# A change to a kernel

A Trainium2 kernel in raw Bass. Each change is traced through the code before it is run; then its result is given, and at the end why.

## The inputs

The reference program's inputs, by name, type and shape:

~~~text
x: float32 [12500, 32]
src: int32 [412500]
dst: int32 [412500]
edge_type_86: int32 [412500]
L0_gnn_attn_w: float32 [64]
L1_gnn_weight: float32 [16, 32, 32]
L1_gnn_w_comp: float32 [86, 16]
L1_gnn_self_loop_weight: float32 [32, 32]
L1_gnn_A1_w: float32 [32, 32]
L1_gnn_A1_b: float32 [32]
L1_gnn_A2_w: float32 [32, 32]
L1_gnn_A2_b: float32 [32]
L1_gnn_rel_emb: float32 [86, 32]
~~~

## The kernel

This version passes the check below. Parts that the changes do not touch are left out, as marked.

~~~python
from contextlib import ExitStack
import concourse.bass as bass
from concourse import mybir
fp32 = mybir.dt.float32
bf16 = mybir.dt.bfloat16
u32 = mybir.dt.uint32
ALU = mybir.AluOpType
ACT = mybir.ActivationFunctionType
AX = mybir.AxisListType
P = 128
N, D, E = 12500, 32, 412500
RELS, BASES = 86, 16
J = 98
NP = P * J
K = 62
GROUPS = 52
T = K * GROUPS
EP = P * T
EB = 512
NEB = EP // EB
SB = 14
SH = SB // 2
PAIRS = GROUPS // 2
F0 = D + 2
W0 = D + 3
RP = RELS // 2
HD = D // 2
W1 = D + 1 + HD
CN = 2 * D + RELS
JC = 2 * GROUPS
CHUNKS = 7
TB = 3
JQ = J // CHUNKS
WC = RELS * D + CN
PB = 512 // D
BIG = 1.0e38
FAR = 4.0e6
SLOPE = 0.01
EPS = 1e-5
assert E <= EP and T * (P - 1) < E and N <= NP and EP % EB == 0 and J % SB == 0
class Order:
    def __init__(self, engine, sem):
        self.engine, self.sem, self.base, self.count, self.per = engine, sem, 0, 0, None
    def done(self, ins):
        ins.then_inc(self.sem, 1)
        self.count += 1
        self.engine.wait_ge(self.sem, self.base + self.count)
    def enter(self, iteration, per):
        self.start, self.per = self.count, per
        self.base, self.count = self.start + iteration * per, 0
    def leave(self, iterations):
        assert self.count == self.per, (self.count, self.per)
        self.base, self.count = 0, self.start + iterations * self.per
def build(nc, x, src, dst, etype, attn_w, weight, w_comp, self_w, a1_w, a1_b, a2_w, a2_b, rel_emb, out):
    def dram(name, shape, dt=fp32):
        return nc.dram_tensor(name, shape, dt, kind="Internal").ap()
    src_d = dram("src_padded", (EP, 1), u32)
    row_d = dram("row_of_edge", (EP, 1), u32)
# ... lines 59 to 61 left out
    end_d = dram("end_of_node", (1 + NP,))
    feat0_d = dram("layer0_rows", (NP, F0))
    sdst_d = dram("dst_scores", (NP, 1))
    z0_d = dram("dst_score_at_starts", (EP, 1))
# ... lines 66 to 71 left out
    with ExitStack() as ctx:
        def sb(name, shape, dt=fp32):
            return ctx.enter_context(nc.sbuf_tensor(name, shape, dt))
        def sem(name):
            return ctx.enter_context(nc.semaphore(name))
        cont = sb("same_dst_as_before", [P, T])
        sdst_e = sb("dst_score_of_edge", [P, JC * D])
        curr = sdst_e[:, :].rearrange("p (j c) -> p j c", c=D)
        xt = sb("x_nodes", [P, J, D])
        h = sb("h_nodes", [P, J, D])
        agg = sb("aggregate_nodes", [P, J, W0])
        yhat = agg[:, :, :].rearrange("p j c -> p (j c)")[:, 0:J * D].rearrange("p (j c) -> p j c", c=D)
        zeros = sb("zeros", [P, K * D // 2])
        wall = sb("weights", [D + 1, WC])
        wlow = sb("weights_low", [D + 1, WC], bf16)
        wa = sb("weights_a", [P, WC], bf16)
        wb = sb("weights_b", [P, WC], bf16)
# ... lines 89 to 93 left out
        rel_t = sb("rel_emb_t", [D, RELS])
        a1b = sb("a1_and_bias", [D, D + 1])
# ... lines 96 to 99 left out
        nid = sb("node_id", [P, J])
# ... lines 101 to 103 left out
        end = sb("end", [P, J])
# ... lines 105 to 108 left out
        scat = sb("start_index", [P, J], u32)
        last = sb("last_edge_index", [P, J], u32)
        srclast = sb("src_of_last_edge", [P, J], u32)
        idx = sb("edge_row_index", [P, 2, K], u32)
        one = sb("chunk_scalars", [P, 16])
        first_u = sb("first_dst_index", [P, 1], u32)
        cedge_u = sb("first_segment_end_index", [P, 1], u32)
# ... lines 116 to 123 left out
        AW = 25800
        arena = sb("arena", [P, AW])
        def view(at, shape, dt=None):
            n = 1
            for s in shape:
                n *= s
            assert at + n <= AW
            v = arena[:, at:at + n]
            if dt is not None:
                v = v.bitcast(dt)
                shape = shape[:-1] + [shape[-1] * (2 if dt == bf16 else 1)]
            if len(shape) == 2:
                v = v.rearrange("p (a b) -> p a b", b=shape[1])
            if len(shape) == 3:
                v = v.rearrange("p (a b c) -> p a b c", b=shape[1], c=shape[2])
            return v
        place_at = [0]
        def take(shape, dt=None):
            v = view(place_at[0], shape, dt)
            n = 1
            for size in shape:
                n *= size
            place_at[0] += n
            return v
        srci, eti, dsti, dstf = (view(i * T, [T], dt) for i, dt in enumerate((u32, u32, u32, None)))
        samples = view(4 * T, [NEB])
        junk = sdst_e[:, 0:T]
        blocks = view(4 * T + NEB, [SB, EB])
        par = view(4 * T + NEB, [T, 2])
        rowi = eti
        z0 = view(0, [T])
        place_at[0] = 0
        g0 = view(4 * T + NEB + SB * EB, [2, K, F0])
        r0 = take([K, W0])
        r0t = take([D + 1, K + 1])
        x0x = take([D + 1, K + 1])
        e0 = take([K])
        el0 = take([K])
        neg0 = take([K])
        tm0 = take([K])
        d0 = take([2 * K])
# ... lines 165 to 189 left out
        ct1 = take([2 * P])
        cn1 = take([P])
        ps = ctx.enter_context(nc.psum_tensor("ps", [P, 8, 512], fp32))
        b0t = ps[:, 0:5, :].rearrange("p b c -> p (b c)")[:, 0:(D + 1) * (K + 1)].rearrange(
            "p (c k) -> p c k", k=K + 1)
        x0b = ps[:, 5, 0:K]
        sdp = ps[:, 6, 0:K]
        neg0p, slope0 = (ps[:, 7, i * K:(i + 1) * K] for i in range(2))
        m0 = ps[:, 7, 2 * K:4 * K + 2].rearrange("p (a k) -> p a k", a=2)
# ... lines 199 to 205 left out
        s_w = sem("s_w")
        s_pool_init = sem("s_pool_init")
        s_set = sem("s_set")
        s_v = sem("s_v")
# ... lines 210 to 213 left out
        s_samples = sem("s_samples")
        s_row = sem("s_row")
        s_index_d = sem("s_index_d")
        s_kblk = sem("s_kblk")
        s_blk = [sem(f"s_blk{i}") for i in range(2)]
        s_blk_used = sem("s_blk_used")
        s_end = sem("s_end")
        s_end_d = sem("s_end_d")
        s_start = sem("s_start")
# ... lines 223 to 225 left out
        s_sq = sem("s_sq")
        s_sdst = sem("s_sdst")
        s_sdst_d = sem("s_sdst_d")
        s_feat0 = sem("s_feat0")
        s_feat0_d = sem("s_feat0_d")
        s_zero_d = sem("s_zero_d")
        s_zero1_d = sem("s_zero1_d")
        s_z0_d = sem("s_z0_d")
        s_z0 = sem("s_z0")
        s_y0init = sem("s_y0init")
        s_idx0 = [sem(f"s_idx0_{i}") for i in range(2)]
        s_g0 = [sem(f"s_g0_{i}") for i in range(2)]
        s_g0_free = sem("s_g0_free")
        s_d0 = sem("s_d0")
        s_x0 = sem("s_x0")
        s_sde = sem("s_sde")
        s_sdp = sem("s_sdp")
        s_scan0 = sem("s_scan0")
        s_r0 = sem("s_r0")
        s_r0_d = [sem(f"s_r0_d{i}") for i in range(2)]
        s_r0_free = sem("s_r0_free")
        s_cin = sem("s_cin")
        s_ct = sem("s_ct")
# ... lines 249 to 258 left out
        s_wparts = sem("s_wparts")
# ... lines 260 to 266 left out
        s_wrel = sem("s_wrel")
# ... lines 268 to 300 left out
        SEG = -(-J // CHUNKS // TB) * TB
        SEGS = [SEG] * (CHUNKS - 1) + [J - SEG * (CHUNKS - 1)]
# ... lines 303 to 306 left out
        def edges(ap, lo, hi):
            return ap[lo * T:hi * T].rearrange("(p t) -> p t", t=T)
        def nodes(ap, lo, hi):
            return ap[lo * J:hi * J, :].rearrange("(p j) c -> p j c", j=J)
        def flat(ap):
            return ap.rearrange("p c k -> p (c k)")
        def by_edge(ap):
            return ap[:, :, 1:K + 1].rearrange("p c k -> p k c")
        def spread(ap, shape):
            return ap.unsqueeze(len(ap.shape)).to_broadcast(shape)
        block = ctx.enter_context(nc.Block())
        @block.sync
        def _(sp):
# ... lines 320 to 332 left out
            src_c = src_d.rearrange("(p t) c -> p (t c)", t=T)
            sp.dma_start(src_c, srci).then_inc(s_src_d, 16)
            sp.wait_ge(s_src_d, 16)
            for b in range(2):
                sp.dma_start(idx[:, b, :], src_c[:, b * K:(b + 1) * K]).then_inc(s_idx0[b], 16)
            sp.wait_ge(s_feat0, 1)
            sp.dma_start(feat0_d.rearrange("(p j) c -> p j c", j=J), agg[:, :, 0:F0]).then_inc(s_feat0_d, 16)
            sp.wait_ge(s_sdst, 1)
            sp.dma_start(sdst_d.rearrange("(p j) c -> p (j c)", j=J), small[:, :]).then_inc(s_sdst_d, 16)
            sp.wait_ge(s_dstf, 1)
# ... lines 343 to 345 left out
            sp.dma_start(prev[1:P, :], dst_chunks[0:P - 1, T - 1:T],
                         allow_slow_non_contiguous=True).then_inc(s_prev, 16)
            sp.dma_start(last_d.rearrange("(k c) -> k c", c=1),
                         dst_d.rearrange("(k e) c -> k (e c)", e=EB)[:, EB - 1:EB],
                         allow_slow_non_contiguous=True).then_inc(s_last_d, 16)
            sp.wait_ge(s_last_d, 16)
            sp.dma_start(samples, last_d.partition_broadcast(P)).then_inc(s_samples, 16)
            sp.wait_ge(s_set, 2)
            sp.dma_start(basis.rearrange("b (i o) -> b i o", o=D), weight).then_inc(s_w, 16)
            sp.dma_start(comp_t[:, :], w_comp.rearrange("r b -> b r"), allow_slow_non_contiguous=True)\
                .then_inc(s_w, 16)
            sp.dma_start(rel_t[:, :], rel_emb.rearrange("r a -> a r"), allow_slow_non_contiguous=True) \
                .then_inc(s_w, 16)
            sp.dma_start(a1b[:, 0:D], a1_w).then_inc(s_w, 16)
            sp.dma_start(a1b[:, D:D + 1], a1_b.rearrange("(a b) -> a b", b=1)).then_inc(s_w, 16)
            sp.dma_start(wself[:, :], self_w).then_inc(s_w, 16)
            for i, (w, bias) in enumerate(((a1_w, a1_b), (a2_w, a2_b))):
                at = RELS * D + i * D
                sp.dma_start(wall[0:D, at:at + D], w.rearrange("o i -> i o"), allow_slow_non_contiguous=True) \
                    .then_inc(s_w, 16)
                sp.dma_start(wall[D:D + 1, at:at + D], bias.rearrange("(a b) -> a b", a=1)).then_inc(s_w, 16)
            quarter = T // 4
            for i in range(4):
                sp.dma_start(z0_d.rearrange("(p t) c -> p (t c)", t=T)[:, i * quarter:(i + 1) * quarter],
                             zeros[:, 0:quarter]).then_inc(s_zero_d, 16)
            sp.wait_ge(s_row, 1)
            sp.dma_start(row_d.rearrange("(p t) c -> p (t c)", t=T), rowi).then_inc(s_index_d, 16)
            sp.dma_start(odd_d.rearrange("(p t) c -> p t c", t=T), par).then_inc(s_index_d, 16)
            sp.dma_start(end_d[0:1].rearrange("(a b) -> a b", a=1), zeros[0:1, 0:1]).then_inc(s_end_d, 16)
            sp.wait_ge(s_wparts, 1)
            high, middle, low = wa, wb, wlow
            for i, part in enumerate((high, middle, low)):
                sp.dma_start(wbias[i:i + 1, :], part[D:D + 1, RELS * D:WC]).then_inc(s_wplaced, 16)
            sp.wait_ge(s_wplaced, 48)
            for to, parts in ((wa, (middle, low, high)), (wb, (low, high, middle))):
                for i, part in enumerate(parts):
                    sp.dma_start(to[(i + 1) * D:(i + 2) * D, :], part[0:D, :]).then_inc(s_wplaced, 16)
            sp.wait_ge(s_end, 1)
            sp.dma_start(end_d[1:1 + NP].rearrange("(p j) -> p j", j=J), end[:, :]).then_inc(s_end_d, 16)
            sp.wait_ge(s_end_d, 32)
            sp.dma_start(start[:, :], end_d[0:NP].rearrange("(p j) -> p j", j=J)).then_inc(s_start, 16)
            row_c = row_d.rearrange("(p t) c -> p (t c)", t=T)
            sp.wait_ge(s_z0_d, 16 * J)
            sp.dma_start(z0, z0_d.rearrange("(p t) c -> p (t c)", t=T)).then_inc(s_z0, 16)
            z1_h = z1_d.rearrange("(p k t) c -> p k (t c)", p=P, t=K // 2)
            r0_c = r0_d.rearrange("(p t) c -> p t c", t=T)
            def store0(b, g, turn):
                sp.wait_ge(s_r0, g + 1)
                sp.dma_start(r0_c[:, bass.ds(g * K, K), :], r0).then_inc(s_r0_d[b], 16)
                sp.wait_ge(s_r0_d[b], 16 * turn)
                sp.sem_inc(s_r0_free, 1)
                sp.dma_start(z1_h[:, bass.ds(g * 2, 2), :], zeros[:, :].unsqueeze(1).to_broadcast([P, 2, K * D // 2])) \
                    .then_inc(s_zero1_d, 16)
            with sp.Fori(0, PAIRS - 1) as it:
                for b in range(2):
                    store0(b, 2 * it + b, it + 1)
                    sp.dma_start(idx[:, b, :], src_c[:, bass.ds((2 * it + b + 2) * K, K)]).then_inc(s_idx0[b], 16)
            for b in range(2):
                store0(b, GROUPS - 2 + b, PAIRS)
            for b in range(2):
                sp.wait_ge(s_g0[b], 16 * K * PAIRS)
                sp.dma_start(idx[:, b, :], row_c[:, b * K:(b + 1) * K]).then_inc(s_idx1[b], 16)
            t_j = table_d.rearrange("(p j r) c -> p j (r c)", j=J, r=RP)
            def store_table(b, n):
                sp.wait_ge(s_ev_act, 6 * n + 12)
                sp.wait_ge(s_ev_dve, 4 * n + 8)
                sp.dma_start(t_j[:, bass.ds(n, 1), :].rearrange("p a c -> p (a c)"),
                             tb[:, b, :, :].rearrange("p r c -> p (r c)")).then_inc(s_tb[b], 16)
# ... lines 414 to 428 left out
            def load1(at):
                sp.dma_start(z1, z1_c[:, bass.ds(at, K), :]).then_inc(s_z1, 16)
            def load_odd(b, at):
                sp.dma_start(odd[:, b, :], odd_c[:, bass.ds(at * 2, 2 * K)]).then_inc(s_odd[b], 16)
            def store1(b, g, turn):
                sp.wait_ge(s_r1, g + 1)
                sp.dma_start(r1_c[:, bass.ds(g * K, K), :], r1).then_inc(s_r1_d[b], 16)
                sp.wait_ge(s_r1_d[b], 16 * turn)
                sp.sem_inc(s_r1_free, 1)
# ... lines 438 to 465 left out
            sp.wait_ge(s_out_d, stores * 16)
            sp.wait_ge(s_zero1_d, 16 * GROUPS)
            sp.wait_ge(s_feat0_d, 16)
            sp.wait_ge(s_sdst_d, 16)
            sp.wait_ge(s_h1_d, 16)
# ... lines 471 to 473 left out
        def _(pool):
            def gather(tile, table, index, done):
                pool.indirect_dma_start(tile, None, table, bass.IndirectOffsetOnAxis(ap=index, axis=0)) \
                    .then_inc(done, 16)
# ... lines 478 to 481 left out
            pool.affine_select(out=ident[:, :], in_=ident[:, :], compare_op=ALU.not_equal, fill=1.0,
                               base=0, pattern=[[-1, P]], channel_multiplier=1).then_inc(s_pool_init, 1)
            pool.wait_ge(s_feat0_d, 16)
            for b in range(2):
                pool.wait_ge(s_idx0[b], 16)
                for k in range(K):
                    gather(g0[:, b, k, :], feat0_d, idx[:, b, k:k + 1], s_g0[b])
            pool.wait_ge(s_kblk, 1)
            pool.wait_ge(s_dst_d, 16)
            pool.wait_ge(s_index_d, 32)
            dst_b = dst_d.rearrange("(k e) c -> k (e c)", e=EB)
            for j in range(J):
                if j % SH == 0 and j >= SB:
                    pool.wait_ge(s_blk_used, j // SH - 1)
                gather(blocks[:, j % SB, :], dst_b, kblk[:, j:j + 1], s_blk[j // SH % 2])
            pool.wait_ge(s_nodeidx, 1)
            pool.wait_ge(s_zero_d, 64)
            pool.wait_ge(s_sdst_d, 16)
            gather(y0init, sdst_d, first_u[:, 0:1], s_y0init)
            for j in range(J):
                pool.indirect_dma_start(z0_d, bass.IndirectOffsetOnAxis(ap=scat[:, j:j + 1], axis=0),
                                        small[:, j:j + 1], None, bounds_check=EP - 1, oob_is_err=False) \
                    .then_inc(s_z0_d, 16)
            with pool.Fori(1, PAIRS) as it:
                for b in range(2):
                    pool.wait_ge(s_idx0[b], 16 * (it + 1))
                    pool.wait_ge(s_g0_free, 2 * it + b - 1)
                    pool.nop(nofuse=True)
                    for k in range(K):
                        gather(g0[:, b, k, :], feat0_d, idx[:, b, k:k + 1], s_g0[b])
            def fix(rows, width, all_stored, turn):
                pool.wait_ge(all_stored, GROUPS + 1)
                gather(crow[:, 0:width], rows, cedge_u[:, 0:1], s_crow)
                pool.wait_ge(s_cfix, turn)
                pool.indirect_dma_start(rows, bass.IndirectOffsetOnAxis(ap=cedge_u[:, 0:1], axis=0),
                                        cfix[:, 0:width], None).then_inc(s_cfix_d, 16)
                pool.wait_ge(s_cfix_d, 16 * turn)
            fix(r0_d, W0, s_r0_free, 1)
            for j in range(J):
                gather(agg[:, j, :], r0_d, last[:, j:j + 1], s_agg0[j // JQ])
            pool.wait_ge(s_zero1_d, 16 * GROUPS)
            for j in range(J):
                if j == SEG * (CHUNKS - 2):
# ... lines 525 to 544 left out
        @block.scalar
        def _(act):
            act.wait_ge(s_sqrt_in, 1)
            act.activation(curr[:, 0:J, :], agg[:, :, 0:D], ACT.Square).then_inc(s_sq, 1)
            act.wait_ge(s_sqrt_in, 2)
            act.activation(rstd[:, :], small[:, :], ACT.Sqrt).then_inc(s_sqrt, 1)
            act.wait_ge(s_pool_init, 4)
            act.activation(identb[:, :], ident[:, :], ACT.Copy).then_inc(s_identb, 1)
            act.wait_ge(s_wps, 1)
            per = 5
            for q in range(0, D, per):
                n = min(per, D - q)
                act.activation(wall[0:D, 0:RELS * D].rearrange("i (r o) -> i o r", o=D)[:, q:q + n, :],
                               ps[0:D, q // per, 0:n * RELS].rearrange("i (o r) -> i o r", r=RELS),
                               ACT.Copy).then_inc(s_wrel, 1)
            act.activation(wall[:, RELS * D + 2 * D:WC], ps[0:D + 1, 7, 0:RELS], ACT.Copy).then_inc(s_wrel, 1)
            act.wait_ge(s_sde, 1)
            act.activation(sdp, sdst_e[:, 0:K], ACT.Copy).then_inc(s_sdp, 1)
            def soft0(g, b, more):
                act.wait_ge(s_d0, g + 1)
                act.activation(x0b, d0[:, K:2 * K], ACT.Exp)
                act.activation(x0x[:, :, 1:K + 1], d0[:, 0:K].unsqueeze(1).to_broadcast([P, D + 1, K]), ACT.Exp) \
                    .then_inc(s_x0, 1)
                if more:
                    act.activation(sdp, sdst_e[:, bass.ds((g + 1) * K, K)], ACT.Copy).then_inc(s_sdp, 1)
                act.wait_ge(s_r0_free, g + 1)
                act.activation(r0[:, :, D + 2], idx[:, b, :], ACT.Copy)
                act.activation(r0[:, :, D + 1], m0[:, b, 1:K + 1], ACT.Copy)
                act.wait_ge(s_scan0, g + 1)
                act.activation(r0[:, :, 0:D + 1], by_edge(r0t), ACT.Copy).then_inc(s_r0, 1)
            with act.Fori(0, PAIRS - 1) as it:
                for b in range(2):
                    soft0(2 * it + b, b, True)
            soft0(GROUPS - 2, 0, True)
            soft0(GROUPS - 1, 1, False)
            act.wait_ge(s_cd, 1)
            act.activation(cd[0:D + 1, :], cd[0:D + 1, :], ACT.Exp).then_inc(s_cx, 1)
            act.wait_ge(s_ce, 1)
            act.activation(one[:, 9:11], one[:, 9:11], ACT.Exp).then_inc(s_cex, 1)
            def root(c):
                at = slice(c * JQ, (c + 1) * JQ)
                act.wait_ge(s_sqrt_in, 3 + c)
                act.activation(rstd[:, at], small[:, at], ACT.Sqrt).then_inc(s_sqrt, 1)
# ... lines 588 to 590 left out
            def take_transposed(b):
                act.activation(hT[:, b, :], ps[:, 7, 0:2 * P], ACT.Copy).then_inc(s_hT, 1)
            act.wait_ge(s_tp, 1)
            take_transposed(0)
# ... lines 595 to 621 left out
            def pair(b, turn):
                act.wait_ge(s_odd[b], 16 * turn)
                act.activation(oddp[b], odd[:, b, :], ACT.Copy)
            def y_starts(g):
                act.activation(contx[:, :, 1:K + 1], cont[:, bass.ds(g * K, K)].unsqueeze(1).to_broadcast([P, D, K]),
                               ACT.Copy)
                act.activation(zp[:, :, 0], ylast[:, :], ACT.Copy)
                act.wait_ge(s_z1, 16 * (g + 1))
                act.activation(by_edge(zp), z1, ACT.Copy).then_inc(s_zp, 1)
            def edges1(g, b, turn):
# ... lines 632 to 643 left out
                act.activation(curr[:, bass.ds(2 * g, 2), :].rearrange("p a c -> p (a c)"),
                               ps[:, 7, 2 * P:2 * P + 2 * D], ACT.Copy).then_inc(s_curr, 1)
                act.wait_ge(s_scan1, g + 1)
                if turn is not None:
                    y_starts(g + 1)
                act.wait_ge(s_r1_free, g + 1)
                act.activation(r1, by_edge(r1t), ACT.Copy).then_inc(s_r1, 1)
            act.wait_ge(s_yl, 1)
            pair(0, 1)
# ... lines 653 to 658 left out
        @block.tensor
        def _(pe):
            pe.wait_ge(s_w, 160)
            bas = basis.rearrange("b (i o) -> b i o", o=D)
            for q in range(D):
                nc.tensor.matmul(ps[0:D, q // 5, q % 5 * RELS:(q % 5 + 1) * RELS], bas[:, :, q], comp_t[:, :],
                                 start=True, stop=True)
            nc.tensor.matmul(ps[0:D + 1, 7, 0:RELS], a1b[:, :], rel_t[:, :], start=True, stop=True) \
                .then_inc(s_wps, 1)
            pe.wait_ge(s_pool_init, 4)
            pe.wait_ge(s_wrel, 8)
            pe.wait_ge(s_cin, 1)
            for i in range(3):
                ins = nc.tensor.transpose(ps[0:D + 1, 0, i * P:(i + 1) * P], cin[:, i, :], ident[:, :])
            ins.then_inc(s_ct, 1)
            pe.wait_ge(s_cback, 1)
            nc.tensor.transpose(ps[:, 1, 0:D + 1], cn[0:D + 1, :], ident[0:D + 1, 0:D + 1])
            nc.tensor.transpose(ps[:, 1, D + 1:2 * D + 2], cy[0:D + 1, :], ident[0:D + 1, 0:D + 1]) \
                .then_inc(s_cb, 1)
            pe.wait_ge(s_h1, 1)
            pe.wait_ge(s_identb, 1)
            pe.wait_ge(s_wplaced, 9 * 16)
            def transpose_slot(n):
                parts = hsp[:, bass.ds(n, 1), :].rearrange("p a c -> p (a c)")
                for i in range(2):
                    ins = nc.tensor.matmul(ps[:, 7, i * P:(i + 1) * P], parts[:, i * P:(i + 1) * P], identb[:, :],
                                           start=True, stop=True)
                ins.then_inc(s_tp, 1)
            transpose_slot(0)
            pe.nop(nofuse=True).then_inc(s_pnode, 1)
# ... lines 689 to 715 left out
            with pe.Fori(0, GROUPS) as g:
# ... lines 717 to 721 left out
                for i in range(2):
                    ins = nc.tensor.matmul(ps[:, 7, 2 * P + i * D:2 * P + (i + 1) * D], cT[0:D, i, :], wself[:, :],
                                           start=True, stop=True)
                ins.then_inc(s_cmm, 1)
            pe.wait_ge(s_cin, 2)
            for i in range(2):
                ins = nc.tensor.transpose(ps[0:D, 0, i * P:(i + 1) * P], cin[:, i, 0:D], ident[:, :])
            ins.then_inc(s_ct, 1)
            pe.wait_ge(s_cback, 2)
            nc.tensor.transpose(ps[:, 1, 0:D], cn1[0:D, :], ident[0:D, 0:D]).then_inc(s_cb, 1)
        @block.vector
        def _(v):
# ... lines 734 to 739 left out
            v.memset(prev, -1.0)
            v.memset(dsti[:, pad:T], NP - 1).then_inc(s_set, 1)
            v.memset(zeros[:, :], 0.0)
            v.memset(ones3[:, :], 1.0)
            v.memset(wall[D:D + 1, 0:RELS * D], 0.0).then_inc(s_set, 1)
            v.memset(agg[:, :, D:D + 1], 1.0)
            v.wait_ge(s_pool_init, 2)
            v.tensor_copy(nid[:, :], nid_u[:, :])
            done(v.tensor_copy(cbase, cbase_u[:, :]))
            roots = [0]
            def layer_norm(at, count, xc, sq, to, square=None):
                sm, wide = small[:, at], [P, count, D]
                done(v.tensor_reduce(sm, xt[:, at, :], AX.X, ALU.add))
                done(v.tensor_scalar(sm, sm, -1.0 / D, None, ALU.mult))
                if square is None:
                    done(v.tensor_tensor(xc, xt[:, at, :], spread(sm, wide), ALU.add))
                    done(v.tensor_tensor(sq, xc, xc, ALU.mult))
                else:
                    v.tensor_tensor(xc, xt[:, at, :], spread(sm, wide), ALU.add).then_inc(s_sqrt_in, 1)
                    v.wait_ge(square, 1)
                done(v.tensor_reduce(sm, sq, AX.X, ALU.add))
                v.tensor_scalar(sm, sm, 1.0 / D, EPS, ALU.mult, ALU.add).then_inc(s_sqrt_in, 1)
                roots[0] += 1
                v.wait_ge(s_sqrt, roots[0])
                done(v.reciprocal(sm, rstd[:, at]))
                return v.scalar_tensor_tensor(out=to, in0=xc, scalar=0.0, in1=spread(sm, wide), op0=ALU.max,
                                              op1=ALU.mult)
            v.wait_ge(s_x, 5 * 16)
            sq0, h0 = curr[:, 0:J, :], agg[:, :, 0:D]
            done(layer_norm(slice(0, J), J, h0, sq0, h0, s_sq))
            def weighted(half):
                w = wattn[:, half * D:(half + 1) * D].unsqueeze(1).to_broadcast([P, J, D])
                done(v.tensor_tensor(sq0, h0, w, ALU.mult))
            weighted(0)
            v.tensor_reduce(agg[:, :, D + 1], sq0, AX.X, ALU.add).then_inc(s_feat0, 1)
            v.wait_ge(s_feat0, 1)
            weighted(1)
            v.tensor_reduce(small[:, :], sq0, AX.X, ALU.add).then_inc(s_sdst, 1)
            v.wait_ge(s_sdst, 1)
            v.wait_ge(s_in, 12 * 16)
            v.tensor_copy(dstf, dsti).then_inc(s_dstf, 1)
            v.wait_ge(s_dstf, 1)
            v.wait_ge(s_src_d, 16)
            hrow = junk.bitcast(u32)
            done(v.tensor_scalar(hrow, eti, 1, None, ALU.logical_shift_right))
            done(v.scalar_tensor_tensor(out=par[:, :, 1], in0=hrow, scalar=-2.0, in1=eti, op0=ALU.mult, op1=ALU.add))
            done(v.scalar_tensor_tensor(out=rowi, in0=srci, scalar=float(RP), in1=hrow, op0=ALU.mult, op1=ALU.add))
            v.tensor_scalar(par[:, :, 0], par[:, :, 1], -1.0, 1.0, ALU.mult, ALU.add).then_inc(s_row, 1)
            v.wait_ge(s_samples, 16)
            for j in range(J):
                done(v.tensor_scalar(junk[:, 0:NEB], samples, nid[:, j:j + 1], None, ALU.is_le, ALU.add,
                                     accum_out=kcnt[:, j:j + 1]))
            done(v.tensor_scalar(kcnt[:, :], kcnt[:, :], float(NEB - 1), None, ALU.min))
            v.tensor_copy(kblk[:, :], kcnt[:, :]).then_inc(s_kblk, 1)
            v.tensor_copy(first_u[:, :], dsti[:, 0:1])
            v.tensor_tensor(cont[:, 1:T], dstf[:, 1:T], dstf[:, 0:T - 1], ALU.is_equal)
            done(v.tensor_scalar(junk, dstf, dstf[:, 0:1], None, ALU.is_equal, ALU.add, accum_out=cnt))
            v.wait_ge(s_prev, 16)
            done(v.tensor_tensor(cont[:, 0:1], dstf[:, 0:1], prev, ALU.is_equal))
            v.tensor_scalar(full, cnt, float(T), None, ALU.is_equal)
            done(v.tensor_tensor(cedge, cbase, cnt, ALU.add))
            v.tensor_tensor(thr, full, cont[:, 0:1], ALU.mult)
            done(v.tensor_scalar(cedge_u[:, :], cedge, -1.0, None, ALU.add))
            v.wait_ge(s_w, 160)
            v.wait_ge(s_wrel, 8)
            rest = junk[0:D + 1, 0:WC]
            done(v.tensor_copy(wa[0:D + 1, :], wall[:, :]))
            done(v.tensor_tensor(rest, wall[:, :], wa[0:D + 1, :], ALU.subtract))
            done(v.tensor_copy(wb[0:D + 1, :], rest))
            done(v.tensor_tensor(rest, rest, wb[0:D + 1, :], ALU.subtract))
            v.tensor_copy(wlow[:, :], rest).then_inc(s_wparts, 1)
            v.wait_ge(s_wparts, 1)
            for q in range(J // SH):
                v.wait_ge(s_blk[q % 2], 16 * SH * (q // 2 + 1))
                for i in range(SH):
                    j = q * SH + i
                    ins = v.tensor_scalar(junk[:, 0:EB], blocks[:, j % SB, :], nid[:, j:j + 1], None, ALU.is_le,
                                          ALU.add, accum_out=ccnt[:, j:j + 1])
                    if i < SH - 1:
                        done(ins)
                ins.then_inc(s_blk_used, 1)
                v.wait_ge(s_blk_used, q + 1)
            v.scalar_tensor_tensor(out=end[:, :], in0=kcnt[:, :], scalar=float(EB), in1=ccnt[:, :], op0=ALU.mult,
                                   op1=ALU.add).then_inc(s_end, 1)
            v.wait_ge(s_start, 16)
            done(v.tensor_tensor(nonempty[:, :], start[:, :], end[:, :], ALU.is_lt))
            done(v.tensor_scalar(kcnt[:, :], nonempty[:, :], -FAR, FAR, ALU.mult, ALU.add))
            v.tensor_tensor(scat[:, :], start[:, :], kcnt[:, :], ALU.add)
            v.tensor_scalar(last[:, :], end[:, :], -1.0, 0.0, ALU.add, ALU.max).then_inc(s_nodeidx, 1)
            v.wait_ge(s_z0, 16)
            v.wait_ge(s_y0init, 16)
            v.wait_ge(s_nodeidx, 1)
            v.tensor_tensor_scan(sdst_e[:, 0:T], cont[:, :], z0, y0init, ALU.mult, ALU.add).then_inc(s_sde, 1)
            v.wait_ge(s_sde, 1)
            v.memset(m0[:, 1, K:K + 1], -BIG).then_inc(s_g0_free, 2)
            v.memset(x0x[:, :, 0:1], 0.0)
            v.memset(r0t[:, :, K:K + 1], 0.0).then_inc(s_r0_free, 1)
            v.wait_ge(s_r0_free, 1)
            with v.Fori(0, PAIRS) as it:
                order.enter(it, 14)
                for b in range(2):
                    g = 2 * it + b
                    at = bass.ds(g * K, K)
                    done(v.tensor_scalar(neg0p, cont[:, at], BIG, -BIG, ALU.mult, ALU.add))
                    v.tensor_copy(neg0, neg0p)
                    v.tensor_copy(b0t[:, :, 0], r0t[:, :, K])
                    v.wait_ge(s_sdp, g + 1)
                    v.wait_ge(s_g0[b], 16 * K * (it + 1))
                    done(v.tensor_tensor(e0, g0[:, b, :, D + 1], sdp, ALU.add))
                    done(v.tensor_scalar(slope0, e0, SLOPE, None, ALU.mult))
                    done(v.tensor_tensor(el0, slope0, e0, ALU.max))
                    v.tensor_copy(m0[:, b, 0:1], m0[:, 1 - b, K:K + 1])
                    done(v.tensor_tensor_scan(m0[:, b, 1:K + 1], neg0p, el0, m0[:, 1 - b, K:K + 1], ALU.add, ALU.max))
                    v.tensor_tensor(d0[:, K:2 * K], el0, m0[:, b, 1:K + 1], ALU.subtract)
                    done(v.tensor_tensor(tm0, m0[:, b, 0:K], neg0, ALU.add))
                    done(v.tensor_tensor(d0[:, 0:K], tm0, m0[:, b, 1:K + 1], ALU.subtract))
                    v.nop(nofuse=True).then_inc(s_d0, 1)
                    v.wait_ge(s_x0, g + 1)
                    v.tensor_tensor(by_edge(b0t), g0[:, b, :, 0:D + 1], spread(x0b, [P, K, D + 1]), ALU.mult) \
                        .then_inc(s_g0_free, 1)
                    v.wait_ge(s_g0_free, g + 3)
                    v.tensor_tensor_scan(flat(r0t), flat(x0x), flat(b0t), 0.0, ALU.mult, ALU.add).then_inc(s_scan0, 1)
                    v.wait_ge(s_scan0, g + 1)
                    v.wait_ge(s_r0, g + 1)
                order.leave(PAIRS)
            F, C = D + 1, P - 1
            v.tensor_copy(cin[:, 0, :], r0t[:, :, K])
            v.tensor_copy(cin[:, 1, :], m0[:, 1, K:K + 1].to_broadcast([P, F]))
# ... lines 868 to 877 left out
            v.tensor_tensor(cd[0:F, 0:C], cf[0:F, 0:C], cy[0:F, 1:P], ALU.subtract)
            v.tensor_tensor(cd[0:F, P:P + C], maxs, cy[0:F, 1:P], ALU.subtract).then_inc(s_cd, 1)
            v.wait_ge(s_cx, 1)
            done(v.tensor_tensor(cf[0:F, 0:C], sums, cd[0:F, P:P + C], ALU.mult))
# ... lines 882 to 909 left out
                def place(first, count, part):
                    return v.tensor_copy(blocks8[:, :, first:first + count, :],
                                         part.unsqueeze(2).to_broadcast([P, JQ, count, D]))
# ... lines 913 to 922 left out
            def slot(n, b):
                v.wait_ge(s_tb_free, n + 1)
                for q in (1, 3, 5):
                    rels = min(PB, RELS - q * PB)
                    v.wait_ge(s_pbank, 6 * n + q + 1)
                    v.tensor_copy(tb[:, b, q * PB:q * PB + rels, 0:D],
                                  ps[:, q, 0:rels * D].rearrange("p (r c) -> p r c", c=D)).then_inc(s_ev_dve, 1)
                v.wait_ge(s_ev_act, 6 * n + 10)
                v.tensor_copy(tb[:, b, :, D + 1:W1].rearrange("p (r a) c -> p r a c", a=2),
                              xs[:, b, :].rearrange("p (a c) -> p a c", a=2).unsqueeze(1)
                              .to_broadcast([P, RP, 2, HD])).then_inc(s_ev_dve, 1)
# ... lines 934 to 995 left out
INPUTS = ["x", "src", "dst", "edge_type_86", "L0_gnn_attn_w", "L1_gnn_weight", "L1_gnn_w_comp",
          "L1_gnn_self_loop_weight", "L1_gnn_A1_w", "L1_gnn_A1_b", "L1_gnn_A2_w", "L1_gnn_A2_b", "L1_gnn_rel_emb"]
def kernel(**inputs):
# ... lines 999 to 1003 left out
    for name in INPUTS:
        a = np.ascontiguousarray(inputs[name])
        arrays[f"in_{name}"] = a
        args.append(nc.dram_tensor(f"in_{name}", a.shape, mybir.dt.from_np(a.dtype), kind="ExternalInput").ap())
    args.append(nc.dram_tensor("out_0", (N, D), fp32, kind="ExternalOutput").ap())
# ... lines 1009 to 1012 left out
~~~

## The check

Each version is built for the chip and then run in the instruction-level simulator with its race detector on. The run must end, and the outputs must be finite and agree with the reference within bounds. A version can fail by a data race, a semaphore race, a deadlock, NaN or inf, wrong values, a read of memory that it has not written, or a refusal by the build. The simulator fills memory that was never written with NaN and refuses most reads of bytes that still belong to an earlier tile.

## Change 1, to the kernel above

~~~diff
--- before.py
+++ after.py
@@ -21,6 +21,8 @@
 SB = 14
 SH = SB // 2
 PAIRS = GROUPS // 2
+NB = 4
+QUADS = GROUPS // NB
 F0 = D + 2
 W0 = D + 3
 RP = RELS // 2
@@ -109,7 +111,7 @@
         scat = sb("start_index", [P, J], u32)
         last = sb("last_edge_index", [P, J], u32)
         srclast = sb("src_of_last_edge", [P, J], u32)
-        idx = sb("edge_row_index", [P, 2, K], u32)
+        idx = sb("edge_row_index", [P, NB, K], u32)
         one = sb("chunk_scalars", [P, 16])
         first_u = sb("first_dst_index", [P, 1], u32)
         cedge_u = sb("first_segment_end_index", [P, 1], u32)
@@ -148,12 +150,14 @@
         srci, eti, dsti, dstf = (view(i * T, [T], dt) for i, dt in enumerate((u32, u32, u32, None)))
         samples = view(4 * T, [NEB])
         junk = sdst_e[:, 0:T]
-        blocks = view(4 * T + NEB, [SB, EB])
+        blocks = view(0, [SB, EB])
         par = view(4 * T + NEB, [T, 2])
         rowi = eti
         z0 = view(0, [T])
         place_at[0] = 0
-        g0 = view(4 * T + NEB + SB * EB, [2, K, F0])
+        g0_from_top = view(AW - NB * K * F0, [NB, K, F0])
+        g0 = [g0_from_top[:, NB - 1 - b, :, :] for b in range(NB)]
+        feat0 = agg[:, :, :].rearrange("p j c -> p (j c)")[:, 0:J * F0].rearrange("p (j c) -> p j c", c=F0)
         r0 = take([K, W0])
         r0t = take([D + 1, K + 1])
         x0x = take([D + 1, K + 1])
@@ -190,6 +194,8 @@
         ct1 = take([2 * P])
         cn1 = take([P])
         ps = ctx.enter_context(nc.psum_tensor("ps", [P, 8, 512], fp32))
+        counted = ps[:, 6:8, :].rearrange("p b c -> p (b c)")[:, 0:NEB]
+        nidp = ps[:, 7, 512 - J:512]
         b0t = ps[:, 0:5, :].rearrange("p b c -> p (b c)")[:, 0:(D + 1) * (K + 1)].rearrange(
             "p (c k) -> p c k", k=K + 1)
         x0b = ps[:, 5, 0:K]
@@ -233,8 +239,8 @@
         s_z0_d = sem("s_z0_d")
         s_z0 = sem("s_z0")
         s_y0init = sem("s_y0init")
-        s_idx0 = [sem(f"s_idx0_{i}") for i in range(2)]
-        s_g0 = [sem(f"s_g0_{i}") for i in range(2)]
+        s_idx0 = [sem(f"s_idx0_{i}") for i in range(NB)]
+        s_g0 = [sem(f"s_g0_{i}") for i in range(NB)]
         s_g0_free = sem("s_g0_free")
         s_d0 = sem("s_d0")
         s_x0 = sem("s_x0")
@@ -242,7 +248,7 @@
         s_sdp = sem("s_sdp")
         s_scan0 = sem("s_scan0")
         s_r0 = sem("s_r0")
-        s_r0_d = [sem(f"s_r0_d{i}") for i in range(2)]
+        s_r0_d = [sem(f"s_r0_d{i}") for i in range(NB)]
         s_r0_free = sem("s_r0_free")
         s_cin = sem("s_cin")
         s_ct = sem("s_ct")
@@ -333,10 +339,10 @@
             src_c = src_d.rearrange("(p t) c -> p (t c)", t=T)
             sp.dma_start(src_c, srci).then_inc(s_src_d, 16)
             sp.wait_ge(s_src_d, 16)
-            for b in range(2):
+            for b in range(NB):
                 sp.dma_start(idx[:, b, :], src_c[:, b * K:(b + 1) * K]).then_inc(s_idx0[b], 16)
             sp.wait_ge(s_feat0, 1)
-            sp.dma_start(feat0_d.rearrange("(p j) c -> p j c", j=J), agg[:, :, 0:F0]).then_inc(s_feat0_d, 16)
+            sp.dma_start(feat0_d.rearrange("(p j) c -> p j c", j=J), feat0).then_inc(s_feat0_d, 16)
             sp.wait_ge(s_sdst, 1)
             sp.dma_start(sdst_d.rearrange("(p j) c -> p (j c)", j=J), small[:, :]).then_inc(s_sdst_d, 16)
             sp.wait_ge(s_dstf, 1)
@@ -372,6 +378,13 @@
             sp.dma_start(row_d.rearrange("(p t) c -> p (t c)", t=T), rowi).then_inc(s_index_d, 16)
             sp.dma_start(odd_d.rearrange("(p t) c -> p t c", t=T), par).then_inc(s_index_d, 16)
             sp.dma_start(end_d[0:1].rearrange("(a b) -> a b", a=1), zeros[0:1, 0:1]).then_inc(s_end_d, 16)
+            sp.wait_ge(s_end, 1)
+            sp.dma_start(end_d[1:1 + NP].rearrange("(p j) -> p j", j=J), end[:, :]).then_inc(s_end_d, 16)
+            sp.wait_ge(s_end_d, 32)
+            sp.dma_start(start[:, :], end_d[0:NP].rearrange("(p j) -> p j", j=J)).then_inc(s_start, 16)
+            row_c = row_d.rearrange("(p t) c -> p (t c)", t=T)
+            sp.wait_ge(s_z0_d, 16 * J)
+            sp.dma_start(z0, z0_d.rearrange("(p t) c -> p (t c)", t=T)).then_inc(s_z0, 16)
             sp.wait_ge(s_wparts, 1)
             high, middle, low = wa, wb, wlow
             for i, part in enumerate((high, middle, low)):
@@ -380,13 +393,6 @@
             for to, parts in ((wa, (middle, low, high)), (wb, (low, high, middle))):
                 for i, part in enumerate(parts):
                     sp.dma_start(to[(i + 1) * D:(i + 2) * D, :], part[0:D, :]).then_inc(s_wplaced, 16)
-            sp.wait_ge(s_end, 1)
-            sp.dma_start(end_d[1:1 + NP].rearrange("(p j) -> p j", j=J), end[:, :]).then_inc(s_end_d, 16)
-            sp.wait_ge(s_end_d, 32)
-            sp.dma_start(start[:, :], end_d[0:NP].rearrange("(p j) -> p j", j=J)).then_inc(s_start, 16)
-            row_c = row_d.rearrange("(p t) c -> p (t c)", t=T)
-            sp.wait_ge(s_z0_d, 16 * J)
-            sp.dma_start(z0, z0_d.rearrange("(p t) c -> p (t c)", t=T)).then_inc(s_z0, 16)
             z1_h = z1_d.rearrange("(p k t) c -> p k (t c)", p=P, t=K // 2)
             r0_c = r0_d.rearrange("(p t) c -> p t c", t=T)
             def store0(b, g, turn):
@@ -396,14 +402,14 @@
                 sp.sem_inc(s_r0_free, 1)
                 sp.dma_start(z1_h[:, bass.ds(g * 2, 2), :], zeros[:, :].unsqueeze(1).to_broadcast([P, 2, K * D // 2])) \
                     .then_inc(s_zero1_d, 16)
-            with sp.Fori(0, PAIRS - 1) as it:
-                for b in range(2):
-                    store0(b, 2 * it + b, it + 1)
-                    sp.dma_start(idx[:, b, :], src_c[:, bass.ds((2 * it + b + 2) * K, K)]).then_inc(s_idx0[b], 16)
+            with sp.Fori(0, QUADS - 1) as it:
+                for b in range(NB):
+                    store0(b, NB * it + b, it + 1)
+                    sp.dma_start(idx[:, b, :], src_c[:, bass.ds((NB * it + b + NB) * K, K)]).then_inc(s_idx0[b], 16)
+            for b in range(NB):
+                store0(b, GROUPS - NB + b, QUADS)
             for b in range(2):
-                store0(b, GROUPS - 2 + b, PAIRS)
-            for b in range(2):
-                sp.wait_ge(s_g0[b], 16 * K * PAIRS)
+                sp.wait_ge(s_g0[b], 16 * K * QUADS)
                 sp.dma_start(idx[:, b, :], row_c[:, b * K:(b + 1) * K]).then_inc(s_idx1[b], 16)
             t_j = table_d.rearrange("(p j r) c -> p j (r c)", j=J, r=RP)
             def store_table(b, n):
@@ -482,10 +488,12 @@
             pool.affine_select(out=ident[:, :], in_=ident[:, :], compare_op=ALU.not_equal, fill=1.0,
                                base=0, pattern=[[-1, P]], channel_multiplier=1).then_inc(s_pool_init, 1)
             pool.wait_ge(s_feat0_d, 16)
-            for b in range(2):
+            def first0(b):
                 pool.wait_ge(s_idx0[b], 16)
                 for k in range(K):
-                    gather(g0[:, b, k, :], feat0_d, idx[:, b, k:k + 1], s_g0[b])
+                    gather(g0[b][:, k, :], feat0_d, idx[:, b, k:k + 1], s_g0[b])
+            first0(0)
+            first0(1)
             pool.wait_ge(s_kblk, 1)
             pool.wait_ge(s_dst_d, 16)
             pool.wait_ge(s_index_d, 32)
@@ -494,6 +502,7 @@
                 if j % SH == 0 and j >= SB:
                     pool.wait_ge(s_blk_used, j // SH - 1)
                 gather(blocks[:, j % SB, :], dst_b, kblk[:, j:j + 1], s_blk[j // SH % 2])
+            first0(2)
             pool.wait_ge(s_nodeidx, 1)
             pool.wait_ge(s_zero_d, 64)
             pool.wait_ge(s_sdst_d, 16)
@@ -502,13 +511,14 @@
                 pool.indirect_dma_start(z0_d, bass.IndirectOffsetOnAxis(ap=scat[:, j:j + 1], axis=0),
                                         small[:, j:j + 1], None, bounds_check=EP - 1, oob_is_err=False) \
                     .then_inc(s_z0_d, 16)
-            with pool.Fori(1, PAIRS) as it:
-                for b in range(2):
+            first0(3)
+            with pool.Fori(1, QUADS) as it:
+                for b in range(NB):
                     pool.wait_ge(s_idx0[b], 16 * (it + 1))
-                    pool.wait_ge(s_g0_free, 2 * it + b - 1)
+                    pool.wait_ge(s_g0_free, NB * it + b - 1)
                     pool.nop(nofuse=True)
                     for k in range(K):
-                        gather(g0[:, b, k, :], feat0_d, idx[:, b, k:k + 1], s_g0[b])
+                        gather(g0[b][:, k, :], feat0_d, idx[:, b, k:k + 1], s_g0[b])
             def fix(rows, width, all_stored, turn):
                 pool.wait_ge(all_stored, GROUPS + 1)
                 gather(crow[:, 0:width], rows, cedge_u[:, 0:1], s_crow)
@@ -545,7 +555,7 @@
         @block.scalar
         def _(act):
             act.wait_ge(s_sqrt_in, 1)
-            act.activation(curr[:, 0:J, :], agg[:, :, 0:D], ACT.Square).then_inc(s_sq, 1)
+            act.activation(curr[:, 0:J, :], feat0[:, :, 0:D], ACT.Square).then_inc(s_sq, 1)
             act.wait_ge(s_sqrt_in, 2)
             act.activation(rstd[:, :], small[:, :], ACT.Sqrt).then_inc(s_sqrt, 1)
             act.wait_ge(s_pool_init, 4)
@@ -557,10 +567,11 @@
                 act.activation(wall[0:D, 0:RELS * D].rearrange("i (r o) -> i o r", o=D)[:, q:q + n, :],
                                ps[0:D, q // per, 0:n * RELS].rearrange("i (o r) -> i o r", r=RELS),
                                ACT.Copy).then_inc(s_wrel, 1)
-            act.activation(wall[:, RELS * D + 2 * D:WC], ps[0:D + 1, 7, 0:RELS], ACT.Copy).then_inc(s_wrel, 1)
+            act.activation(wall[:, RELS * D + 2 * D:WC], ps[0:D + 1, 6, 2 * RELS:3 * RELS], ACT.Copy).then_inc(s_wrel, 1)
             act.wait_ge(s_sde, 1)
             act.activation(sdp, sdst_e[:, 0:K], ACT.Copy).then_inc(s_sdp, 1)
-            def soft0(g, b, more):
+            def soft0(g, u, more):
+                b = u % 2
                 act.wait_ge(s_d0, g + 1)
                 act.activation(x0b, d0[:, K:2 * K], ACT.Exp)
                 act.activation(x0x[:, :, 1:K + 1], d0[:, 0:K].unsqueeze(1).to_broadcast([P, D + 1, K]), ACT.Exp) \
@@ -568,15 +579,15 @@
                 if more:
                     act.activation(sdp, sdst_e[:, bass.ds((g + 1) * K, K)], ACT.Copy).then_inc(s_sdp, 1)
                 act.wait_ge(s_r0_free, g + 1)
-                act.activation(r0[:, :, D + 2], idx[:, b, :], ACT.Copy)
+                act.activation(r0[:, :, D + 2], idx[:, u, :], ACT.Copy)
                 act.activation(r0[:, :, D + 1], m0[:, b, 1:K + 1], ACT.Copy)
                 act.wait_ge(s_scan0, g + 1)
                 act.activation(r0[:, :, 0:D + 1], by_edge(r0t), ACT.Copy).then_inc(s_r0, 1)
-            with act.Fori(0, PAIRS - 1) as it:
-                for b in range(2):
-                    soft0(2 * it + b, b, True)
-            soft0(GROUPS - 2, 0, True)
-            soft0(GROUPS - 1, 1, False)
+            with act.Fori(0, QUADS - 1) as it:
+                for u in range(NB):
+                    soft0(NB * it + u, u, True)
+            for u in range(NB):
+                soft0(GROUPS - NB + u, u, u < NB - 1)
             act.wait_ge(s_cd, 1)
             act.activation(cd[0:D + 1, :], cd[0:D + 1, :], ACT.Exp).then_inc(s_cx, 1)
             act.wait_ge(s_ce, 1)
@@ -659,11 +670,12 @@
         @block.tensor
         def _(pe):
             pe.wait_ge(s_w, 160)
+            pe.wait_ge(s_kblk, 1)
             bas = basis.rearrange("b (i o) -> b i o", o=D)
             for q in range(D):
                 nc.tensor.matmul(ps[0:D, q // 5, q % 5 * RELS:(q % 5 + 1) * RELS], bas[:, :, q], comp_t[:, :],
                                  start=True, stop=True)
-            nc.tensor.matmul(ps[0:D + 1, 7, 0:RELS], a1b[:, :], rel_t[:, :], start=True, stop=True) \
+            nc.tensor.matmul(ps[0:D + 1, 6, 2 * RELS:3 * RELS], a1b[:, :], rel_t[:, :], start=True, stop=True) \
                 .then_inc(s_wps, 1)
             pe.wait_ge(s_pool_init, 4)
             pe.wait_ge(s_wrel, 8)
@@ -742,7 +754,7 @@
             v.memset(zeros[:, :], 0.0)
             v.memset(ones3[:, :], 1.0)
             v.memset(wall[D:D + 1, 0:RELS * D], 0.0).then_inc(s_set, 1)
-            v.memset(agg[:, :, D:D + 1], 1.0)
+            v.memset(feat0[:, :, D:D + 1], 1.0)
             v.wait_ge(s_pool_init, 2)
             v.tensor_copy(nid[:, :], nid_u[:, :])
             done(v.tensor_copy(cbase, cbase_u[:, :]))
@@ -765,13 +777,13 @@
                 return v.scalar_tensor_tensor(out=to, in0=xc, scalar=0.0, in1=spread(sm, wide), op0=ALU.max,
                                               op1=ALU.mult)
             v.wait_ge(s_x, 5 * 16)
-            sq0, h0 = curr[:, 0:J, :], agg[:, :, 0:D]
+            sq0, h0 = curr[:, 0:J, :], feat0[:, :, 0:D]
             done(layer_norm(slice(0, J), J, h0, sq0, h0, s_sq))
             def weighted(half):
                 w = wattn[:, half * D:(half + 1) * D].unsqueeze(1).to_broadcast([P, J, D])
                 done(v.tensor_tensor(sq0, h0, w, ALU.mult))
             weighted(0)
-            v.tensor_reduce(agg[:, :, D + 1], sq0, AX.X, ALU.add).then_inc(s_feat0, 1)
+            v.tensor_reduce(feat0[:, :, D + 1], sq0, AX.X, ALU.add).then_inc(s_feat0, 1)
             v.wait_ge(s_feat0, 1)
             weighted(1)
             v.tensor_reduce(small[:, :], sq0, AX.X, ALU.add).then_inc(s_sdst, 1)
@@ -785,13 +797,14 @@
             done(v.scalar_tensor_tensor(out=par[:, :, 1], in0=hrow, scalar=-2.0, in1=eti, op0=ALU.mult, op1=ALU.add))
             done(v.scalar_tensor_tensor(out=rowi, in0=srci, scalar=float(RP), in1=hrow, op0=ALU.mult, op1=ALU.add))
             v.tensor_scalar(par[:, :, 0], par[:, :, 1], -1.0, 1.0, ALU.mult, ALU.add).then_inc(s_row, 1)
+            done(v.tensor_copy(nidp, nid[:, :]))
             v.wait_ge(s_samples, 16)
             for j in range(J):
-                done(v.tensor_scalar(junk[:, 0:NEB], samples, nid[:, j:j + 1], None, ALU.is_le, ALU.add,
+                done(v.tensor_scalar(counted, samples, nidp[:, j:j + 1], None, ALU.is_le, ALU.add,
                                      accum_out=kcnt[:, j:j + 1]))
+            v.tensor_copy(first_u[:, :], dsti[:, 0:1])
             done(v.tensor_scalar(kcnt[:, :], kcnt[:, :], float(NEB - 1), None, ALU.min))
             v.tensor_copy(kblk[:, :], kcnt[:, :]).then_inc(s_kblk, 1)
-            v.tensor_copy(first_u[:, :], dsti[:, 0:1])
             v.tensor_tensor(cont[:, 1:T], dstf[:, 1:T], dstf[:, 0:T - 1], ALU.is_equal)
             done(v.tensor_scalar(junk, dstf, dstf[:, 0:1], None, ALU.is_equal, ALU.add, accum_out=cnt))
             v.wait_ge(s_prev, 16)
@@ -800,20 +813,11 @@
             done(v.tensor_tensor(cedge, cbase, cnt, ALU.add))
             v.tensor_tensor(thr, full, cont[:, 0:1], ALU.mult)
             done(v.tensor_scalar(cedge_u[:, :], cedge, -1.0, None, ALU.add))
-            v.wait_ge(s_w, 160)
-            v.wait_ge(s_wrel, 8)
-            rest = junk[0:D + 1, 0:WC]
-            done(v.tensor_copy(wa[0:D + 1, :], wall[:, :]))
-            done(v.tensor_tensor(rest, wall[:, :], wa[0:D + 1, :], ALU.subtract))
-            done(v.tensor_copy(wb[0:D + 1, :], rest))
-            done(v.tensor_tensor(rest, rest, wb[0:D + 1, :], ALU.subtract))
-            v.tensor_copy(wlow[:, :], rest).then_inc(s_wparts, 1)
-            v.wait_ge(s_wparts, 1)
             for q in range(J // SH):
                 v.wait_ge(s_blk[q % 2], 16 * SH * (q // 2 + 1))
                 for i in range(SH):
                     j = q * SH + i
-                    ins = v.tensor_scalar(junk[:, 0:EB], blocks[:, j % SB, :], nid[:, j:j + 1], None, ALU.is_le,
+                    ins = v.tensor_scalar(junk[:, 0:EB], blocks[:, j % SB, :], nidp[:, j:j + 1], None, ALU.is_le,
                                           ALU.add, accum_out=ccnt[:, j:j + 1])
                     if i < SH - 1:
                         done(ins)
@@ -826,6 +830,15 @@
             done(v.tensor_scalar(kcnt[:, :], nonempty[:, :], -FAR, FAR, ALU.mult, ALU.add))
             v.tensor_tensor(scat[:, :], start[:, :], kcnt[:, :], ALU.add)
             v.tensor_scalar(last[:, :], end[:, :], -1.0, 0.0, ALU.add, ALU.max).then_inc(s_nodeidx, 1)
+            v.wait_ge(s_w, 160)
+            v.wait_ge(s_wrel, 8)
+            rest = junk[0:D + 1, 0:WC]
+            done(v.tensor_copy(wa[0:D + 1, :], wall[:, :]))
+            done(v.tensor_tensor(rest, wall[:, :], wa[0:D + 1, :], ALU.subtract))
+            done(v.tensor_copy(wb[0:D + 1, :], rest))
+            done(v.tensor_tensor(rest, rest, wb[0:D + 1, :], ALU.subtract))
+            v.tensor_copy(wlow[:, :], rest).then_inc(s_wparts, 1)
+            v.wait_ge(s_wparts, 1)
             v.wait_ge(s_z0, 16)
             v.wait_ge(s_y0init, 16)
             v.wait_ge(s_nodeidx, 1)
@@ -835,33 +848,32 @@
             v.memset(x0x[:, :, 0:1], 0.0)
             v.memset(r0t[:, :, K:K + 1], 0.0).then_inc(s_r0_free, 1)
             v.wait_ge(s_r0_free, 1)
-            with v.Fori(0, PAIRS) as it:
-                order.enter(it, 14)
-                for b in range(2):
-                    g = 2 * it + b
+            with v.Fori(0, QUADS) as it:
+                order.enter(it, 6 * NB)
+                for u in range(NB):
+                    g, b = NB * it + u, u % 2
                     at = bass.ds(g * K, K)
                     done(v.tensor_scalar(neg0p, cont[:, at], BIG, -BIG, ALU.mult, ALU.add))
                     v.tensor_copy(neg0, neg0p)
                     v.tensor_copy(b0t[:, :, 0], r0t[:, :, K])
                     v.wait_ge(s_sdp, g + 1)
-                    v.wait_ge(s_g0[b], 16 * K * (it + 1))
-                    done(v.tensor_tensor(e0, g0[:, b, :, D + 1], sdp, ALU.add))
+                    v.wait_ge(s_g0[u], 16 * K * (it + 1))
+                    done(v.tensor_tensor(e0, g0[u][:, :, D + 1], sdp, ALU.add))
                     done(v.tensor_scalar(slope0, e0, SLOPE, None, ALU.mult))
                     done(v.tensor_tensor(el0, slope0, e0, ALU.max))
                     v.tensor_copy(m0[:, b, 0:1], m0[:, 1 - b, K:K + 1])
                     done(v.tensor_tensor_scan(m0[:, b, 1:K + 1], neg0p, el0, m0[:, 1 - b, K:K + 1], ALU.add, ALU.max))
                     v.tensor_tensor(d0[:, K:2 * K], el0, m0[:, b, 1:K + 1], ALU.subtract)
                     done(v.tensor_tensor(tm0, m0[:, b, 0:K], neg0, ALU.add))
-                    done(v.tensor_tensor(d0[:, 0:K], tm0, m0[:, b, 1:K + 1], ALU.subtract))
-                    v.nop(nofuse=True).then_inc(s_d0, 1)
+                    v.tensor_tensor(d0[:, 0:K], tm0, m0[:, b, 1:K + 1], ALU.subtract).then_inc(s_d0, 1)
                     v.wait_ge(s_x0, g + 1)
-                    v.tensor_tensor(by_edge(b0t), g0[:, b, :, 0:D + 1], spread(x0b, [P, K, D + 1]), ALU.mult) \
+                    v.tensor_tensor(by_edge(b0t), g0[u][:, :, 0:D + 1], spread(x0b, [P, K, D + 1]), ALU.mult) \
                         .then_inc(s_g0_free, 1)
                     v.wait_ge(s_g0_free, g + 3)
                     v.tensor_tensor_scan(flat(r0t), flat(x0x), flat(b0t), 0.0, ALU.mult, ALU.add).then_inc(s_scan0, 1)
                     v.wait_ge(s_scan0, g + 1)
                     v.wait_ge(s_r0, g + 1)
-                order.leave(PAIRS)
+                order.leave(QUADS)
             F, C = D + 1, P - 1
             v.tensor_copy(cin[:, 0, :], r0t[:, :, K])
             v.tensor_copy(cin[:, 1, :], m0[:, 1, K:K + 1].to_broadcast([P, F]))
~~~

### Trace

1. The hunks, in order.
- Constants: NB = 4, QUADS = 52/4 = 13.
- `idx` grows from 2 to 4 slots.
- Arena: `blocks` moves to column 0, `g0` becomes four slots counted down from the top, and `feat0` is a dense view of `agg`.
- PSUM: `counted` is in banks 6 and 7, `nidp` in bank 7.
- Semaphores `s_idx0`, `s_g0` and `s_r0_d` become four each.
- Sync: four index loads, the feat0 store, the end/start/z0 block moved ahead of `s_wparts`, and a loop of QUADS - 1 = 12 trips with an unrolled tail.
- Pool: `first0(0..3)` are spread out and the loop runs 1..12.
- Scalar: Square on feat0, last weight copy from bank 6, and `soft0` takes u.
- Tensor: a wait on `s_kblk`, and the last matmul goes to bank 6.
- Vector: feat0, nidp, counted, `first_u` moved earlier, the weight split moved after `s_nodeidx`, 24 ordered steps per trip, and the nop removed.

2. Arena columns. T = 3224 and NEB = 806. srci is 0..3224, eti/rowi 3224..6448, dsti 6448..9672, dstf 9672..12896, samples 12896..13702, and par 13702..20150. New blocks take 14*512 = 7168, so 0..7168. One g0 slot is 62*34 = 2108: g0[0] 23692..25800, g0[1] 21584..23692, g0[2] 19476..21584, g0[3] 17368..19476. The top equals AW, so the view assertion holds.

3. Do block gathers overwrite live srci, rowi or dsti? Pool first waits `s_kblk`, `s_dst_d` 16 and `s_index_d` 32. The srci store ended before `v.wait_ge(s_src_d, 16)`, which precedes s_kblk. The vector reads of srci and eti end before s_row, and the rowi store is inside s_index_d 32. The store that s_dst_d names reads dstf, not dsti (its line is left out), and vector's copy of dsti into dstf ended before `v.wait_ge(s_dstf, 1)`. One vector read of dsti once came later, `v.tensor_copy(first_u[:, :], dsti[:, 0:1])`, whose column 6448 is inside slot 12. It now stands before the done() of the kcnt minimum, itself before the s_kblk increment, and VectorE is strict FIFO. Later reads use only dstf, from 9672 up.

4. Do g0[2] and g0[3] overwrite par? Both overlap it. `first0(2)` follows the s_index_d 32 wait on Pool, which covers the odd_d store that reads par, and vector last touches par before s_row. `first0(0)` and `first0(1)` start at 21584, above par. Old blocks lay at 13702..20870, so the new home of blocks also keeps `first0(2)` off them.

5. z0 is 0..3224, now over blocks. Its load waits `s_z0_d` 16*98. Those scatters follow s_nodeidx, after every block read. The scan then reads z0 under s_z0, and r0t and x0x are written only after s_sde. r0 through d0 need 2170+2079+2079+4*62+124 = 6700 columns, below 17368. The extents on the left-out lines cannot be checked.

6. Can the reordered Sync queue deadlock? Before `wait s_end` it has issued s_w, s_zero_d, s_index_d and the first end_d write. After s_kblk, Vector reaches s_end from s_prev and s_blk, and Pool's gathers need s_kblk and s_index_d. Sync then loads start, vector gives s_nodeidx, and Pool does first0(2) (index loaded at the beginning), y0init and 98 scatters. s_z0_d completes and z0 is issued. Vector independently waits s_w 160 and s_wrel 8. Tensor needs s_w and s_kblk, and Scalar needs s_wps; neither needs s_end. s_wparts comes, and Sync goes on. No cycle appears in the printed waits.

7. Weight split against neighbours: `rest = junk[...]` lies in sdst_e, width 2902 of 3224. The block loop also writes junk, but ends with `v.wait_ge(s_blk_used, q + 1)`. The scan that overwrites sdst_e follows `v.wait_ge(s_wparts, 1)`. The z0 DMA may run during the split but touches the arena only.

8. PSUM banks. counted is bank 6 whole plus bank 7 columns 0..294; nidp is bank 7 columns 414..512. They are disjoint. Tensor writes banks 0..6 only after s_kblk, which follows every counted write. Does the block loop then collide with it? The loop reads nidp in bank 7, while Tensor uses bank 6 at q=30,31 (0..172) and 172..258 for the former bank 7 matmul. Scalar reads banks 0..6, including 172..258. The banks differ, so the collision rule of the Trainium skill's "PSUM — Partial Sum Buffer" is kept. Removing s_wrel from before the loop is therefore covered.

9. Operand legality: counted is an fp32 vector write; its tensor input samples is SBUF and its scalar is a PSUM pointer. The same skill page says pointer scalars do not count toward the limit of one PSUM tensor input. nidp is written and waited by done() before its first use. kcnt and ccnt remain SBUF accumulators. The 172..258 matmul has start=True and is 86 columns inside one bank; an earlier group's cleared bits do no harm because no group accumulates further.

10. feat0: 98*34 = 3332 of 3430 columns. Columns 0..31 come from the layer norm, 32 from the memset, 33 from the reduce, so every stored element is written. Scalar's Square reads the same feat0 view that vector wrote. agg is later refilled at width 35 from r0_d, after Pool waited s_feat0_d.

11. Gather loop. Init gives s_g0_free 2, and group G's multiply brings it to G+3. Refilling for G needs the multiply of G-4, value G-1, and the wait is `NB*it+b-1` = G-1. First trip G=4: 3. Middle G=26 (it=6,b=2): 25. Last G=51: 50. Vector waits s_g0[u] at 992*(it+1); one prologue fill plus 12 loop fills give 13. Layer 1 waits 992*13 = 12896 on slots 0 and 1, which agrees.

12. idx reload. Sync loads group G+4 after store0 waited s_r0 G+1. Scalar's idx[:, u, :] copy comes before that increment, and vector waited for the gathers even earlier. Last loaded group is 47+4 = 51. s_idx0[b] reaches 16*13 and Pool's last wait is 16*12+16. A later load cannot satisfy an earlier wait, since it depends on that wait's gathers.

13. Stores and outputs: s_r0_d[b] waits 16*(it+1), last 16*13. s_r0_free gets 1+52 = 53, as `fix` waits. Slots of m0 use u%2, so group 51 ends in m0[:,1], which cin reads. Scalar issues sdp for groups 0..51: one initial, 48 in the loop, 3 in the tail, total 52.

14. The ordered count per u is neg0p, e0, slope0, el0, scan, tm0 = 6, times 4 = 24, equal to `6 * NB`. With the nop gone, s_d0 sits on the d0[:,0:K] write itself. The earlier d0[:,K:2K] write precedes the tm0 done(), so both halves are finished for Scalar. Next-group writes of d0 follow `v.wait_ge(s_r0, g + 1)`.

15. Space: idx adds 496 bytes per partition, a small growth, and the total cannot be formed because allocations are left out. Six semaphores are added. The placement of basis is left out; Tensor reads it later now, after s_kblk, and no printed line shows a conflict.

16. Weighing: no fault was found. The riskiest access is the block gather over dsti's first column, closed by the moved first_u copy before s_kblk. The second is vector's bank 7 scalar beside Tensor, closed by the move to bank 6. The remaining doubt is the left-out allocations and aliases. The forecast is a pass.

Verdict before the run: it passes the check (chance of passing: 86 in 100).

### Result

The version passed the check.

## Why change 1 passed

A near version failed with a data race:

~~~text
RaceCondition: Single-core race (core 0)
READ(ps) without proper synchronization with prior op WRITE(ps) which is DVE instruction #28, but this READ is only synchronized with DVE instructions through #26.
Prior Instruction I-6869 : DVE TensorCopy out=[dt.float32@ps_set+3998:[[4096, 128], [1, 98]]] in=[dt.float32@node_id_set:[[98, 128], [1, 98]]] 
[cut]
~~~

From that version to this one:

~~~diff
--- before.py
+++ after.py
@@ -798,5 +798,5 @@
             done(v.scalar_tensor_tensor(out=rowi, in0=srci, scalar=float(RP), in1=hrow, op0=ALU.mult, op1=ALU.add))
             v.tensor_scalar(par[:, :, 0], par[:, :, 1], -1.0, 1.0, ALU.mult, ALU.add).then_inc(s_row, 1)
-            v.tensor_copy(nidp, nid[:, :])
+            done(v.tensor_copy(nidp, nid[:, :]))
             v.wait_ge(s_samples, 16)
             for j in range(J):
~~~

The place that could most easily have broken is the new PSUM copy of the node ids. `nidp` is written by VectorE, and the first `v.tensor_scalar(counted, samples, nidp[:, j:j + 1], ...)` takes it as its pointer scalar with no other VectorE instruction between. What keeps it right is `done(v.tensor_copy(nidp, nid[:, :]))`: `done` increments the order semaphore on the copy and makes VectorE wait for it.

The near version has a bare `v.tensor_copy(nidp, nid[:, :])`. Its message names that copy as DVE instruction #28, at `ps_set+3998`, which is 7*512 + 414, the start of `nidp`. The read is synchronized only through #26. That fits the code: `rowi` is the last write under `done`, `par[:, :, 0]` follows, then the copy. The cut message does not name the reader, which is likely the first `counted` instruction. `v.wait_ge(s_samples, 16)` waits for a DMA and does not order the `nidp` copy.

The deciding rule comes from the message and the skill's VectorE page: program order and the DRAIN do not make a same-engine read after write safe. That page measured stale pointer scalars on trn2 with a `tensor_reduce` producer. This copy was not run on a chip.

The other real risks are closed too: `first_u` is copied before `s_kblk`, and the former bank 7 matmul moved to bank 6.

The trace in hindsight. The forecast was right. Step 9 decided it: "nidp is written and waited by done() before its first use" is exactly the line that the near version lacks. The final weighing ranked the `dsti` overlap and bank 7 above it, although the near run shows the `nidp` wait to be just as necessary. Recounted and matching: the `g0` slots, 13702 and 20870 for the old blocks, 6700 columns, 24 ordered steps, 992*13 = 12896 and `s_r0_free` at 53. Steps 3, 5 and 15 leaned on left-out lines (the `dst_d` store, the remaining arena extents, the placement of `basis`). The pass settles those doubts for the simulator only.

To carry over. When a change copies an operand to a new place for VectorE to read as a pointer scalar, check that a semaphore wait from which that copy's completion follows, or an explicit drain, stands before the first reader; here the wait on the samples DMA between them does not count.
